# A change to a kernel

A Trainium2 kernel in raw Bass. Each change is traced through the code before it is run; then its result is given, and at the end why.

## The inputs

From the reference program:

~~~python
kernel_name = 'mk_vit_tower_cls_d2_tok_img1024_r4_af2195'
~~~

The reference program's inputs, by name, type and shape:

~~~text
x: float32 [32, 3, 96, 96]
cls_tok: float32 [1, 1, 256]
L0_tok_W: float32 [768, 256]
L0_tok_b: float32 [256]
L0_attn_Wq: float32 [256, 256]
L0_attn_bq: float32 [256]
L0_attn_Wk: float32 [256, 256]
L0_attn_bk: float32 [256]
L0_attn_Wv: float32 [256, 256]
L0_attn_bv: float32 [256]
L0_attn_dist_emb: float32 [511, 16]
L0_attn_Wo: float32 [256, 256]
L0_attn_bo: float32 [256]
L0_attn_ln_gamma: float32 [256]
L0_attn_ln_beta: float32 [256]
L0_ffn_ln1_g: float32 [256]
L0_ffn_ln1_b: float32 [256]
L0_ffn_ln2_g: float32 [256]
L0_ffn_ln2_b: float32 [256]
L0_ffn_Wq: float32 [256, 256]
L0_ffn_bq: float32 [256]
L0_ffn_Wk: float32 [256, 256]
L0_ffn_bk: float32 [256]
L0_ffn_Wv: float32 [256, 256]
L0_ffn_bv: float32 [256]
L0_ffn_Wo: float32 [256, 256]
L0_ffn_bo: float32 [256]
L0_ffn_Wr: float32 [256, 8]
L0_ffn_br: float32 [8]
L0_ffn_e_w1: float32 [8, 256, 1024]
L0_ffn_e_b1: float32 [8, 1024]
L0_ffn_e_w2: float32 [8, 1024, 256]
L0_ffn_e_b2: float32 [8, 256]
L1_attn_Wq: float32 [256, 256]
L1_attn_bq: float32 [256]
L1_attn_Wk: float32 [256, 256]
L1_attn_bk: float32 [256]
L1_attn_Wv: float32 [256, 256]
L1_attn_bv: float32 [256]
L1_attn_Wo: float32 [256, 256]
L1_attn_bo: float32 [256]
L1_attn_m: float32 [16]
L1_ffn_qw: float32 [256, 256]
L1_ffn_qb: float32 [256]
L1_ffn_kw: float32 [256, 64]
L1_ffn_kb: float32 [64]
L1_ffn_vw: float32 [256, 64]
L1_ffn_vb: float32 [64]
L1_ffn_ow: float32 [256, 256]
L1_ffn_ob: float32 [256]
L1_ffn_gate_w: float32 [256, 8]
L1_ffn_w1: float32 [8, 256, 512]
L1_ffn_w2: float32 [8, 512, 256]
L1_ffn_norm1_w: float32 [256]
L1_ffn_norm2_w: float32 [256]
~~~

## The kernel

This version passes the check below. Parts that the changes do not touch are left out, as marked.

~~~python
from contextlib import ExitStack
import numpy as np
import concourse.bass as bass
from concourse import mybir
F32 = mybir.dt.float32
I32, U32 = mybir.dt.int32, mybir.dt.uint32
ALU = mybir.AluOpType
ACT = mybir.ActivationFunctionType
AX = mybir.AxisListType
IMAGES, PER = 32, 3
GROUPS = -(-IMAGES // PER)
PATCH, SIDE = 16, 6
SEQ = SIDE * SIDE + 1
TOK = PER * SEQ
E, HEADS, HD = 256, 16, 16
CT = E // 128
# ... lines 17 to 24 left out
EXPERTS = 8
# ... lines 26 to 39 left out
COLS = ["a_bq", "a_bk", "a_bv", "f_g1", "f_b1", "f_g2", "f_b2", "f_bq", "f_bk", "f_bv",
        "g_qb", "g_kb", "g_vb", "l_m"]
MATS = ["a_Wq", "a_Wk", "a_Wv", "a_Wo", "f_Wq", "f_Wk", "f_Wv", "f_Wo", "l_Wq", "l_Wk", "l_Wv",
        "l_Wo", "g_Wq", "g_Wk", "g_Wv", "g_Wo"]
def build_tower(nc, A):
    ctx = ExitStack()
    with ctx:
        def sb(name, shape, dtype=F32):
            return ctx.enter_context(nc.sbuf_tensor("sb_" + name, shape, dtype))
        def sem(name):
            return ctx.enter_context(nc.semaphore(name))
        bank = [ctx.enter_context(nc.psum_tensor(f"bank{i}", [128, 512], F32)) for i in range(8)]
# ... lines 52 to 57 left out
        before = sb("before", [TOK, TOK])
# ... lines 59 to 89 left out
        LOGITS = sb("LOGITS", [TOK, GROUPS, EXPERTS])
# ... lines 91 to 103 left out
        w_dn = [sb(f"w_dn{i}", [128, F0 // 128 * E]) for i in range(2)]
        up3, dn3 = (H_all, SRC_all[:, F1 * CT:]), (SRC_all, SRC_all)
        mid_flat = sb("mid", [128, 2 * REL * HEADS + 2 * HS])
        mid = mid_flat[:, 0:F0 // 128 * TILE].rearrange("p (f t) -> p f t", t=TILE)
        X_dram = nc.dram_tensor("X_dram", [GROUPS * TOK + TILE, E], F32, kind="Internal").ap()
        SUM_dram = nc.dram_tensor("SUM_dram", [GROUPS * TOK + TILE, E], F32, kind="Internal").ap()
        LIST_dram = [nc.dram_tensor(f"LIST_dram{i}", [EXPERTS * SLOTS[i], 2], F32, kind="Internal").ap()
                     for i in range(2)]
        rel_scratch = {n: nc.dram_tensor("scratch_" + n, [2, TOK, REL * HEADS], F32, kind="Internal").ap()
                       for n in ("q", "k")}
        def of_group(t, g, width=E):
            return t[:, bass.ds(g * width, width)]
        DVE_LINKS = {"rel": 10, "causal": 7, "gqa": 8}
# ... lines 117 to 126 stand in the diff
                    xin=[TOK, E], h0=[TOK, E], res=[TOK, E], hold=[TOK, E], work=[TOK, E], work2=[TOK, E],
                    xT=[128, CT, TOK], qT=[128, CT, TOK], kT=[128, CT, TOK], qM=[128, CT, PER, TOK],
                    kB=[128, CT, TOK, HC], vB=[TOK, PER, E], sc=[TOK, HS], pr=[TOK, HS],
                    mx=[TOK, HEADS], sm=[TOK, HEADS], pT=[128, CHUNKS, TOK], cx=[SEQ, PER, E],
                    cT=[128, CT, TOK], st=[TOK, 6], mv=[TOK, 2], va=[TOK, 2], rs=[TOK, 2],
                    st2=[TOK, 6], mv2=[TOK, 2], va2=[TOK, 1], rs2=[TOK, 1]).items():
                L[n] = sb(f"{tag}_{n}", shape)
            L["x3"] = L["pT"][:].rearrange("p t q -> p (t q)").rearrange("p (c j r k) -> p c j (r k)", c=CT, j=PER, r=HPC)
            for n in ("x3", "xin", "xT_psum", "xT", "qk_psum", "v_psum", "qT", "kT", "qM", "kB", "vB", "s_psum",
                      "shifted", "exped", "probs", "pT_psum", "pT", "c_psum", "cx", "cT_psum", "cT", "o_psum",
                      "stat", "rstd", "stat2", "rstd2", "in2", "bias_in", "done", "dve", "pool"):
                if (tag, n) not in (("rel", "in2"), ("causal", "qT")):
                    L["s_" + n] = sem(f"{tag}_{n}")
            return L
        a1 = attention("rel", bank[0:4])
        a2 = attention("causal", bank[4:8])
# ... lines 143 to 149 stand in the diff
        y_flat = a1["qM"][:].rearrange("p c j t -> p (c j t)")
        y_sum, y_rows = y_flat[:, 0:E], y_flat[:, E:2 * E]
        patches = SRC_all[:, 0:PK * TOK].rearrange("p (k t) -> p k t", t=TOK)
        qe = mid_flat[0:TOK, 0:2 * REL * HEADS].rearrange("p (i r) -> p i r", i=2)
        relb = mid_flat[0:TOK, 2 * REL * HEADS:2 * REL * HEADS + 2 * HS].rearrange("p (i r) -> p i r", i=2)
        nT = sb("nT", [128, CT, TOK])
        gT = sb("gT", [128, CT, TOK])
        ln = dict(b=bank[0:4])
        kb_flat = a1["kB"][:].rearrange("p c t h -> p (c t h)")
        ln.update(xin=a1["xin"], hold=a1["hold"], xT=a1["xT"], q=a1["vB"], qT=a1["qT"], cT=a1["cT"],
                           sq=a1["sc"][:, 0:2 * E].rearrange("p (i e) -> p i e", i=2),
                           km=kb_flat[0:TOK, 0:PER * E].rearrange("p (j e) -> p j e", j=PER),
                           kv=kb_flat[:, PER * E:2 * PER * E].rearrange("p (c j d) -> p c j d", c=CT, j=PER))
# ... lines 163 to 165 left out
        for n in ("stat", "rstd", "xin", "xT_psum", "xT", "qkv_psum", "qkv", "squares", "norm2", "norm", "qn",
# ... lines 167 to 180 left out
        s_nT_psum = sem("s_nT_psum")
# ... lines 182 to 185 left out
        s_gT_psum = sem("s_gT_psum")
# ... lines 187 to 299 left out
        def load_expert(eng, M, e, b):
            up, down = (A["e_w1"], A["e_w2"]) if M is m0 else (A["g_w1"], A["g_w2"])
            for dst, src in ((up_of(M, b)[:, 0:CT * M["width"]], up), (down_of(M, b)[:, 0:M["nf"] * E], down)):
                eng.dma_start(dst, src[bass.ds(e, 1)].rearrange("o p n -> p (o n)")).then_inc(s_weights[b], 16)
# ... lines 304 to 309 left out
        def _(sp):
            def load(pairs, done):
                for dst, src in pairs:
                    sp.dma_start(dst, src).then_inc(done, 16)
            def send_relative(n):
                for i, way in enumerate(("q", "k")):
                    sp.wait_ge(s_qe, 6 * n + 3 * i + 3)
                    dst = rel_scratch[way][0]
                    sp.dma_start(dst, qe[:, i, :]).then_inc(s_qe_out[i], 16)
                for i, way in enumerate(("q", "k")):
                    sp.wait_ge(s_qe_out[i], 16 * (n + 1))
                    src = rel_scratch[way]
                    wide = REL * HEADS
                    for j in range(PER):
                        at = src.offset + j * SEQ * wide + (SEQ - 1) * HEADS
# ... lines 325 to 328 left out
                        dst = relb[j * SEQ:(j + 1) * SEQ, i, :]
                        if way == "k":
                            dst = dst.rearrange("p (r h) -> p r h", h=HEADS)
                        sp.dma_start(dst, bass.AP(tensor=src.tensor, offset=at, ap=ap)).then_inc(s_rel_in, 16)
            def relative_block(n, last=False):
                if not last:
                    sp.wait_ge(s_tok, n + 1)
                    at = bass.ds(n + 1, 1)
                    sp.dma_start(patches, A["xT"][at].rearrange("o p k t -> p (o k) t")).then_inc(s_patch, 16)
                send_relative(n)
            sp.dma_start(patches, A["xT"][0]).then_inc(s_patch, 16)
# ... lines 340 to 367 left out
            sp.dma_start(groups_of(H, 0, 1), sum_rows(0, 1)).then_inc(s_back[0], 16)
            sp.dma_start(groups_of(H, 1, GROUPS), sum_rows(1, GROUPS)).then_inc(s_back[1], 16)
            load_expert(sp, m1, 0, 0)
            load_expert(sp, m1, 1, 1)
            lists(m1)
            for k, (lo, hi) in enumerate(SPANS):
                sp.dma_start(groups_of(SRC, lo, hi), sum_rows(lo, hi)).then_inc(s_back[2 + k], 16)
            for lo, hi in SPANS:
                sp.wait_ge(s_fin, hi)
                sp.dma_start(A["out"][:, lo * E:hi * E], H[:, lo * E:hi * E]).then_inc(s_out, 16)
            sp.wait_ge(s_out, 16 * len(SPANS))
        @block.tensor
        def _(pe):
# ... lines 381 to 387 stand in the diff
                pe.wait_ge(L["s_xT"], L["at"] + n + 1)
                for w, dst in (("q", L["b"][1]), ("k", L["b"][2])):
                    for m in range(CT):
                        for c in range(CT):
                            last = nc.tensor.matmul(dst[:, m * TOK:(m + 1) * TOK],
                                                    mat(f"{p}_W{w}", c, m * 128, (m + 1) * 128), L["xT"][:, c, :],
                                                    start=(c == 0), stop=(c == CT - 1))
                last.then_inc(L["s_qk_psum"], 1)
            def project_values(L, n, p):
                pe.wait_ge(L["s_x3"], L["at"] + n + 1)
                for j in range(PER):
                    dst = (L["b"][0][0:TOK, j * E:(j + 1) * E] if j < 2 else L["b"][3][0:TOK, 0:E])
                    for c in range(CT):
                        last = nc.tensor.matmul(dst, L["x3"][:, c, j, :], mat(f"{p}_Wv", c), start=(c == 0), stop=(c == CT - 1))
                last.then_inc(L["s_v_psum"], 1)
            def scores(L, n):
                pe.wait_ge(L["s_qM"], L["at"] + n + 1)
                for c in range(CT):
                    pe.wait_ge(L["s_kB"], CT * (L["at"] + n) + c + 1)
                    for b, (lo, hi) in enumerate(((0, K0), (K0, SEQ))):
                        dst = L["b"][1 + b][0:TOK, 0:(hi - lo) * HEADS].rearrange("p (k h) -> p k h", h=HEADS)
                        for j in range(PER):
                            last = nc.tensor.matmul(dst[:, :, c * HC:(c + 1) * HC], L["qM"][:, c, j, :],
# ... lines 411 to 414 left out
            def transpose_probs(L, n):
                pe.wait_ge(L["s_probs"], L["at"] + n + 1)
                for t in range(CHUNKS):
                    w = min(HPC * SEQ, HS - t * HPC * SEQ)
                    dst = L["b"][0 if t < 3 else 3][0:w, (t % 3) * TOK:(t % 3 + 1) * TOK]
                    last = nc.tensor.transpose(dst, L["pr"][:, t * HPC * SEQ:t * HPC * SEQ + w], ident[0:TOK, 0:TOK])
                last.then_inc(L["s_pT_psum"], 1)
            def contexts(L, n):
                pe.wait_ge(L["s_pT"], L["at"] + n + 1)
                for j in range(PER):
                    dst = L["b"][1][0:SEQ, j * E:(j + 1) * E] if j < 2 else L["b"][2][0:SEQ, 0:E]
                    for t in range(CHUNKS):
                        h = min(HPC, HEADS - t * HPC)
                        at = t * HPC * HD
                        last = nc.tensor.matmul(dst[:, at:at + h * HD],
# ... lines 430 to 442 left out
            def output(L, n, p):
                pe.wait_ge(L["s_cT"], L["at"] + n + 1)
                for c in range(CT):
                    last = nc.tensor.matmul(L["b"][3][0:TOK, 0:E], L["cT"][:, c, :], mat(f"{p}_Wo", c),
                                            start=(c == 0), stop=(c == CT - 1))
                last.then_inc(L["s_o_psum"], 1)
# ... lines 449 to 456 left out
            def distances(n):
                for i, (x, table) in enumerate(((a1["qT"], relq), (a1["kT"], relk))):
                    for part in range(3):
                        u = 3 * i + part
                        lo, hi = REL_CUTS[part], REL_CUTS[part + 1]
                        if u == 0:
                            pe.wait_ge(a1["s_qT"], n + 1)
                        if u == 1:
                            pe.wait_ge(a1["s_kT"], CT * (n + 1))
                        if u >= 2:
                            pe.wait_ge(s_qe, 6 * n + u - 1)
                        dst = a1["b"][1 + u % 2][0:TOK, 0:(hi - lo) * HEADS]
                        dst = dst.rearrange("p (r h) -> p r h", h=HEADS)
                        for c in range(CT):
                            last = nc.tensor.matmul(dst[:, :, c * HC:(c + 1) * HC], x[:, c, :],
# ... lines 472 to 481 stand in the diff
                pe.wait_ge(s_T, n + 1)
                for c in range(CT):
                    last = nc.tensor.matmul(logits_psum, dstT[:, c, :], w[:, c, :],
                                            start=(c == 0), stop=(c == CT - 1))
                last.then_inc(s_logit, 1)
            def rank(M, part):
                lo, hi = PARTS[part]
                pe.wait_ge(M["s_chosen"], part + 1)
                def flat(x):
                    return x[:, lo:hi, :].rearrange("p g e -> p (g e)")
                dst = bank[0][0:TOK, lo * EXPERTS:hi * EXPERTS]
                nc.tensor.matmul(dst, before[:, :], flat(tmp8[1]), start=True, stop=False)
                last = nc.tensor.matmul(dst, ones[:, :], flat(tmp8[2]), start=False, stop=True)
                if part:
                    dst = bank[0][0:TOK, hi * EXPERTS:(hi + 1) * EXPERTS]
                    nc.tensor.matmul(dst, ones[:, :], flat(tmp8[1]), start=True, stop=False)
                    last = nc.tensor.matmul(dst, ones[:, :], flat(tmp8[2]), start=False, stop=True)
                last.then_inc(M["s_rank_psum"], 1)
            def first_layer(n, causal=True, last=False):
# ... lines 501 to 505 left out
                project_values(a1, n, "a")
                if causal:
                    project(a2, m, "f")
                    project_values(a2, m, "f")
                    scores(a2, m)
                pe.wait_ge(s_qe, 6 * n + 6)
                scores(a1, n)
                if not last:
                    embed(n + 1)
                if causal:
                    transpose_probs(a2, m)
                    contexts(a2, m)
                    transpose_ctx(a2, m)
                transpose_probs(a1, n)
                if causal:
                    output(a2, m, "f")
                contexts(a1, n)
                if not last:
# ... lines 524 to 530 stand in the diff
                if causal:
                    router(logits0_psum, m, s_nT, nT, wr0, s_log)
            pe.wait_ge(s_wtok, 16)
            embed(0, first=True)
            pe.wait_ge(s_const, 16 * N_CONST)
            transpose_in(a1, 0)
            project(a1, 0, "a")
            first_layer(0, causal=False)
            pe.wait_ge(s_rest, 16 * N_REST)
            with pe.Fori(1, GROUPS - 1) as n:
                first_layer(n)
            first_layer(GROUPS - 1, last=True)
            m = GROUPS - 1
            transpose_in(a2, m)
            project(a2, m, "f")
            rank(m0, 0)
            project_values(a2, m, "f")
            scores(a2, m)
            transpose_probs(a2, m)
# ... lines 550 to 556 stand in the diff
                pe.wait_ge(M["s_plan"], 1)
                def down(u, f, b):
                    pe.wait_ge(M["s_act"], RING + u * nf + f + 1)
                    return nc.tensor.matmul(bank[5][:, 0:E], mid[:, f, :], down_of(M, b)[:, f * E:(f + 1) * E],
                                            start=(f == 0), stop=(f == nf - 1))
                def tail(u, b):
                    down(u, nf - 2, b)
                    down(u, nf - 1, b).then_inc(M["s_down"], 1)
                def tile(i, b, e, t, parity, u):
                    pe.wait_ge(M["s_x_rows"], 16 * (u + 1))
                    carry_pe(bank[4])
                    pe.wait_ge(M["s_x_T"], u + 1)
                    carry_pe(bank[4])
                    for c in range(CT):
                        last = nc.tensor.transpose(bank[4][:, c * TILE:(c + 1) * TILE],
# ... lines 572 to 577 left out
                    for f in range(nf):
                        pe.wait_ge(M["s_act"], RING + u * nf + f - 3)
                        for c in range(CT):
                            at = c * width + f * 128
                            last = nc.tensor.matmul(bank[f % RING][:, 0:TILE], up_of(M, b)[:, at:at + 128], x_T[:, c, :],
# ... lines 583 to 594 left out
            def cos_block_1(n, first=False):
                if not first:
                    pe.wait_ge(ln["s_done"], n)
                pe.wait_ge(ln["s_xin"], n + 1)
                for c in range(CT):
                    last = nc.tensor.transpose(ln["b"][0][:, c * TOK:(c + 1) * TOK], ln["xin"][:, c * 128:(c + 1) * 128],
                                               ident[0:TOK, 0:TOK])
                last.then_inc(ln["s_xT_psum"], 1)
            def cos_block_2(n):
                pe.wait_ge(ln["s_xT"], n + 1)
                for i, w in enumerate("qkv"):
                    for c in range(CT):
                        last = nc.tensor.matmul(ln["b"][1 + i][0:TOK, 0:E], ln["xT"][:, c, :], mat(f"l_W{w}", c),
# ... lines 608 to 621 left out
                last.then_inc(ln["s_kv_psum"], 1)
            def cos_block_4(n):
                pe.wait_ge(ln["s_qT"], n + 1)
                pe.wait_ge(ln["s_kv"], n + 1)
                for c in range(CT):
                    for j in range(PER):
                        at = c * TOK + j * SEQ
                        last = nc.tensor.matmul(ln["b"][3][:, at:at + SEQ], ln["kv"][:, c, j, :],
                                                ln["qT"][:, c, j * SEQ:(j + 1) * SEQ], start=True, stop=True)
                last.then_inc(ln["s_cT_psum"], 1)
            def cos_block_5(n):
                pe.wait_ge(ln["s_cT"], n + 1)
                for c in range(CT):
# ... lines 635 to 669 stand in the diff
            cos_block_2(0)
            second_layer(0, gqa=False)
            with pe.Fori(1, GROUPS - 1) as n:
                second_layer(n)
# ... lines 674 to 686 stand in the diff
        @block.scalar
# ... lines 688 to 703 stand in the diff
                last.then_inc(L["s_xT"], 1)
                for c in range(CT):
                    last = nc.scalar.activation(
                        L["x3"][:, c].rearrange("p j (r k) -> p j r k", r=HPC),
                        src[:, c * TOK:(c + 1) * TOK].rearrange("p (j k) -> p j k", k=SEQ)[:, :, None, :]
                        .to_broadcast([128, PER, HPC, SEQ]), ACT.Identity,
                        bias=col(p + "_b1", c), scale=col(p + "_g1", c))
                last.then_inc(L["s_x3"], 1)
            def own_rows(L):
                blocks = L["qM"][:].rearrange("p c j (i k) -> p c (j i) k", k=SEQ)
                return blocks[:, :, 0:PER * PER:PER + 1, :]
            def queries_keys(L, n, bq, bk):
                act.wait_ge(L["s_qk_psum"], L["at"] + n + 1)
                if L is a1:
                    for c in range(CT):
                        last = nc.scalar.activation(L["qT"][:, c, :], L["b"][1][:, c * TOK:(c + 1) * TOK], ACT.Identity,
                                                    bias=col(bq, c))
                    last.then_inc(L["s_qT"], 1)
                for c in range(CT):
                    nc.scalar.activation(L["kT"][:, c, :], L["b"][2][:, c * TOK:(c + 1) * TOK], ACT.Identity,
                                         bias=col(bk, c)).then_inc(L["s_kT"], 1)
                if L is not a1:
                    for c in range(CT):
                        last = nc.scalar.activation(own_rows(L)[:, c],
                                                    L["b"][1][:, c * TOK:(c + 1) * TOK].rearrange("p (j k) -> p j k", k=SEQ),
                                                    ACT.Identity, bias=col(bq, c))
                    last.then_inc(L["s_qM"], 1)
            def spread_queries(L, n):
                act.wait_ge(L["s_qT"], n + 1)
                nc.scalar.activation(own_rows(L), L["qT"][:].rearrange("p c (j k) -> p c j k", k=SEQ), ACT.Copy)\
                    .then_inc(L["s_qM"], 1)
            def exps(L, n):
                act.wait_ge(L["s_shifted"], L["at"] + n + 1)
                nc.scalar.activation(L["pr"][:].rearrange("p (h k) -> p k h", h=HEADS),
                                     L["sc"][:].rearrange("p (k h) -> p k h", h=HEADS), ACT.Exp, scale=HD ** -0.5)\
                    .then_inc(L["s_exped"], 1)
            def probs_T(L, n):
                act.wait_ge(L["s_pT_psum"], L["at"] + n + 1)
                full = HPC * SEQ
                nc.scalar.activation(L["pT"][0:full, 0:3, :].rearrange("p t q -> p (t q)"), L["b"][0][0:full, 0:3 * TOK], ACT.Copy)
                nc.scalar.activation(L["pT"][0:full, 3:5, :].rearrange("p t q -> p (t q)"), L["b"][3][0:full, 0:2 * TOK], ACT.Copy)
                nc.scalar.activation(L["pT"][0:SEQ, 5, :], L["b"][3][0:SEQ, 2 * TOK:3 * TOK], ACT.Copy)\
                    .then_inc(L["s_pT"], 1)
            def ctx_out(L, n):
                act.wait_ge(L["s_c_psum"], L["at"] + n + 1)
                nc.scalar.activation(L["cx"][:, 0:2, :].rearrange("p j e -> p (j e)"), L["b"][1][0:SEQ, 0:2 * E], ACT.Copy)
                nc.scalar.activation(L["cx"][:, 2, :], L["b"][2][0:SEQ, 0:E], ACT.Copy).then_inc(L["s_cx"], 1)
            def ctx_T(L, n, bv):
                act.wait_ge(L["s_cT_psum"], L["at"] + n + 1)
                for c in range(CT):
                    last = nc.scalar.activation(L["cT"][:, c, :], L["b"][0][:, c * TOK:(c + 1) * TOK], ACT.Identity,
                                                bias=col(bv, c))
                last.then_inc(L["s_cT"], 1)
            def distances(n):
                for i in range(2):
                    for part in range(3):
# ... lines 760 to 762 left out
                        nc.scalar.activation(qe[:, i, lo * HEADS:hi * HEADS],
                                             a1["b"][1 + u % 2][0:TOK, 0:(hi - lo) * HEADS], ACT.Copy)\
                            .then_inc(s_qe, 1)
            def normed_T(n, first=False):
                act.wait_ge(s_nT_psum, n + 1)
# ... lines 768 to 771 left out
                act.wait_ge(a2["s_in2"], n + 1)
                act.dma_start(X_dram[bass.ds(n * TOK, TOK)], a2["work2"][:]).then_inc(s_rows, 16)
# ... lines 774 to 777 left out
            def first_layer(n, causal=True, last=False):
                m = n - 1
                queries_keys(a1, n, "a_bq", "a_bk")
                distances(n)
                spread_queries(a1, n)
                if causal:
                    copy_scaled(a2, m, "f")
                    queries_keys(a2, m, "f_bq", "f_bk")
                    exps(a2, m)
                    probs_T(a2, m)
                exps(a1, n)
                if causal:
                    ctx_out(a2, m)
                    ctx_T(a2, m, "f_bv")
                probs_T(a1, n)
# ... lines 793 to 795 left out
                ctx_T(a1, n, "a_bv")
# ... lines 797 to 815 left out
            queries_keys(a2, m, "f_bq", "f_bk")
            exps(a2, m)
            probs_T(a2, m)
            ctx_out(a2, m)
            ctx_T(a2, m, "f_bv")
            normed_T(m)
            gate_exps(1)
            def gelus(M, norm, bias):
# ... lines 824 to 826 left out
                def tile(i, b, e, t, parity, u):
# ... lines 828 to 830 left out
                    for c in range(CT):
                        kw = dict(bias=col("f_b2", c), scale=col("f_g2", c)) if norm else {}
                        last = nc.scalar.activation(x_T[:, c, :], bank[4][:, c * TILE:(c + 1) * TILE],
                                                    ACT.Identity if norm else ACT.Copy, **kw)
                    last.then_inc(M["s_x_T"], 1)
                    for f in range(nf):
                        act.wait_ge(M["s_up"], u * nf + f + 1)
                        kw = dict(bias=b_up[b][:, f:f + 1]) if bias else {}
                        nc.scalar.activation(mid[:, f, :], bank[f % RING][:, 0:TILE], ACT.Gelu, **kw)\
# ... lines 840 to 858 left out
            def cos_1(n):
                act.wait_ge(ln["s_xT_psum"], n + 1)
                nc.scalar.activation(ln["xT"][:].rearrange("p c t -> p (c t)"), ln["b"][0][:, 0:CT * TOK], ACT.Copy)\
                    .then_inc(ln["s_xT"], 1)
            def cos_2(n):
                act.wait_ge(ln["s_qkv"], n + 1)
                nc.scalar.activation(ln["sq"][:], ln["q"][:, 0:2, :], ACT.Square).then_inc(ln["s_squares"], 1)
            def cos_3(n):
                act.wait_ge(ln["s_qT_psum"], n + 1)
                nc.scalar.activation(ln["qT"][:].rearrange("p c t -> p (c t)"), ln["b"][0][:, 0:CT * TOK], ACT.Copy)\
                    .then_inc(ln["s_qT"], 1)
            def cos_4(n):
                act.wait_ge(ln["s_cT_psum"], n + 1)
                nc.scalar.activation(ln["cT"][:].rearrange("p c t -> p (c t)"), ln["b"][3][:, 0:CT * TOK], ACT.Copy)\
# ... lines 873 to 901 stand in the diff
            cos_2(0)
            second_layer(0, gqa=False)
            with act.Fori(1, GROUPS - 1) as n:
                second_layer(n)
            second_layer(GROUPS - 1, last=True)
            def sigmoid_exps(part):
                lo, hi = PARTS[part]
                act.wait_ge(s_glg, hi + 1)
                nc.scalar.activation(tmp8[0][:, lo:hi, :], LOGITS[:, lo:hi, :], ACT.Exp, scale=-1.0)\
# ... lines 911 to 917 stand in the diff
            ctx_T(a3, m, "g_vb")
            src_T(m)
            sigmoid_exps(1)
            gelus(m1, False, False)
        @block.vector
        def _(dve):
            link_no = {}
            def link(L, n, ins):
                k = link_no[L["tag"]] = link_no.get(L["tag"], 0) + 1
                ins.then_inc(L["s_dve"], 1)
                dve.wait_ge(L["s_dve"], L["dve_at"] + n * DVE_LINKS[L["tag"]] + k)
            def end_links(L):
# ... lines 930 to 942 left out
            def rel_norm(n):
                dve.wait_ge(a1["s_rstd"], n + 1)
                normed(a1["xin"][:], a1["h0"][:], a1["mv"][:, 0:1], a1["rs"][:, 0:1]).then_inc(a1["s_xin"], 1)
            def causal_pre(n, first=False):
# ... lines 947 to 951 left out
                normed(a2["xin"][:], of_group(H, n), a2["mv"][:, 0:1], a2["rs"][:, 1:2])
                normed(a2["res"][:], of_group(H, n), a2["mv"][:, 0:1], a2["rs"][:, 0:1]).then_inc(a2["s_xin"], 1)
            def keys(L, n):
                for c in range(CT):
                    dve.wait_ge(L["s_kT"], CT * (L["at"] + n) + c + 1)
                    nc.vector.tensor_tensor(
                        L["kB"][:, c], L["kT"][:, c, :, None].to_broadcast([128, TOK, HC]),
                        head_of_row[:, None, :].to_broadcast([128, TOK, HC]), ALU.mult).then_inc(L["s_kB"], 1)
            def values(L, n):
                dve.wait_ge(L["s_v_psum"], L["at"] + n + 1)
                for lo, hi, src in ((0, 2, L["b"][0]), (2, 3, L["b"][3])):
                    w = (hi - lo)
                    v = src[0:TOK, 0:w * E].rearrange("p (j h d) -> p j h d", j=w, h=HEADS)
                    m_ = third_of_head[:, None, :, None].to_broadcast([TOK, w, HEADS, HD])
                    last = nc.vector.tensor_tensor(L["vB"][:, lo:hi, :].rearrange("p j (h d) -> p j h d", h=HEADS),
                                                   v, m_, ALU.mult)
                last.then_inc(L["s_vB"], 1)
            def shift(L, n, extra):
                dve.wait_ge(L["s_s_psum"], L["at"] + n + 1)
                for b, (lo, hi) in enumerate(((0, K0), (K0, SEQ))):
                    s = L["b"][1 + b][0:TOK, 0:(hi - lo) * HEADS].rearrange("p (k h) -> p k h", h=HEADS)
                    o = L["sc"][:, lo * HEADS:hi * HEADS].rearrange("p (k h) -> p k h", h=HEADS)
                    if extra == "rel":
                        ins = nc.vector.tensor_tensor(o, s, relb[:, 0, lo * HEADS:hi * HEADS]
                                                      .rearrange("p (k h) -> p k h", h=HEADS), ALU.add)
                    elif extra == "causal":
                        ins = nc.vector.tensor_tensor(o, s, causal[:, lo:hi, None].to_broadcast(
                            [TOK, hi - lo, HEADS]), ALU.add)
                    else:
                        ins = nc.vector.tensor_copy(o, s)
                link(L, n, ins)
                link(L, n, nc.vector.tensor_reduce(L["mx"][:], L["sc"][:].rearrange("p (k h) -> p h k", h=HEADS),
                                                   AX.X, ALU.max))
                s = L["sc"][:].rearrange("p (k h) -> p k h", h=HEADS)
                nc.vector.tensor_tensor(s, s, L["mx"][:, None, :].to_broadcast([TOK, SEQ, HEADS]), ALU.subtract)\
                    .then_inc(L["s_shifted"], 1)
# ... lines 988 to 994 left out
            def rel_post(n):
# ... lines 996 to 1000 left out
                nc.vector.bn_aggr(a1["mv2"][:], a1["st2"][:]).then_inc(a1["s_stat2"], 1)
                dve.wait_ge(a1["s_rstd2"], n + 1)
                link(a1, n, normed(a1["work2"][:], a1["work"][:], a1["mv2"][:, 0:1], a1["rs2"][:, 0:1]))
                link(a1, n, nc.vector.tensor_tensor(a1["work2"][:], a1["work2"][:], row("a_g"), ALU.mult))
                nc.vector.tensor_tensor(of_group(H, n), a1["work2"][:], a1["hold"][:], ALU.add).then_inc(a1["s_done"], 1)
# ... lines 1006 to 1009 left out
            def gqa_pre(n, body):
# ... lines 1011 to 1017 left out
                normed(a3["xin"][:], of_group(H, n), a3["mv"][:, 0:1], a3["rs"][:, 0:1]).then_inc(a3["s_xin"], 1)
            def logits_in(n, s_in, s_done_, src, bias):
                dve.wait_ge(s_in, n + 1)
                dst = LOGITS[:].rearrange("p g e -> p (g e)")[:, bass.ds(n * EXPERTS, EXPERTS)]
                if bias:
                    nc.vector.tensor_tensor(dst, src, br0[:], ALU.add).then_inc(s_done_, 1)
                else:
                    nc.vector.tensor_copy(dst, src).then_inc(s_done_, 1)
            def causal_norm(n, first=False):
                link(a2, n, nc.vector.bn_stats(a2["st2"][:], a2["work"][:]))
                carry_dve()
                nc.vector.bn_aggr(a2["mv2"][:], a2["st2"][:]).then_inc(a2["s_stat2"], 1)
# ... lines 1030 to 1033 left out
                normed(a2["work2"][:], a2["work"][:], a2["mv2"][:, 0:1], a2["rs2"][:, 0:1]).then_inc(a2["s_in2"], 1)
                end_links(a2)
            def gqa_post(n):
# ... lines 1037 to 1042 left out
                nc.vector.scalar_tensor_tensor(a3["va2"][:], a3["mv2"][:, 0:1], a3["mv2"][:, 0:1], a3["mv2"][:, 1:2],
                                               ALU.mult, ALU.add).then_inc(a3["s_stat2"], 1)
                dve.wait_ge(a3["s_rstd2"], a3["at"] + n + 1)
                dve.wait_ge(s_rows, 32 * (GROUPS + n))
                nc.vector.scalar_tensor_tensor(a3["work2"][:], a3["work"][:], a3["rs2"][:, 0:1], row("g_n1"),
                                               ALU.mult, ALU.mult).then_inc(a3["s_in2"], 1)
            dve.wait_ge(s_const, 16 * N_CONST)
            def first_layer(n, causal=True, last=False):
# ... lines 1051 to 1053 left out
                keys(a1, n)
                values(a1, n)
                if causal:
                    keys(a2, m)
                    values(a2, m)
                    shift(a2, m, "causal")
                    normalise(a2, m)
                dve.wait_ge(s_relsum, n + 1)
                shift(a1, n, "rel")
# ... lines 1063 to 1071 left out
                if not last:
                    assert link_no["rel"] == DVE_LINKS["rel"] + 2
                    link_no["rel"] = 2
# ... lines 1075 to 1111 left out
            def choose1(part):
# ... lines 1113 to 1115 left out
                def pick(src, out):
                    mlink(nc.vector.tensor_reduce(of1(tmp1[0]), of(src), AX.X, ALU.max))
                    mlink(nc.vector.tensor_tensor(of(eq), of(src), wide(tmp1[0]), ALU.is_ge))
# ... lines 1119 to 1155 left out
            def list_entries(M, part):
# ... lines 1157 to 1164 left out
                rank = bank[0][0:TOK, lo * EXPERTS:hi * EXPERTS].rearrange("p (g e) -> p g e", e=EXPERTS)
# ... lines 1166 to 1176 left out
            def plan_tiles(M):
# ... lines 1178 to 1180 left out
                count = bank[0][0:1, n:n + EXPERTS]
# ... lines 1182 to 1212 left out
            keys(a2, m)
            values(a2, m)
            list_entries(m0, 0)
            shift(a2, m, "causal")
# ... lines 1217 to 1223 left out
            def weigh(M, bias):
                def out_of(u, b, e, t):
# ... lines 1226 to 1231 left out
                    src = bank[5][:, 0:E]
                    if bias:
                        nc.vector.tensor_tensor(y_sum[:], src, b_dn[b][:], ALU.add).then_inc(s_y_sum, 1)
                        dve.wait_ge(s_y_sum, u)
                        src = y_sum[:]
                    nc.vector.tensor_scalar(y_rows[:], src, lists_in[:, bass.ds(at + 1, 1)], None, ALU.mult)\
# ... lines 1238 to 1256 left out
            def cos_pre(n):
# ... lines 1258 to 1262 left out
                normed(ln["xin"][:], of_group(H, n), ln["mv"][:, 0:1], ln["rs"][:, 0:1]).then_inc(ln["s_xin"], 1)
            def cos_qkv(n):
                dve.wait_ge(ln["s_qkv_psum"], n + 1)
                for i, b in enumerate(("l_bq", "l_bk", "l_bv")):
                    last = nc.vector.tensor_tensor(ln["q"][:, i, :], ln["b"][1 + i][0:TOK, 0:E], row(b), ALU.add)
                last.then_inc(ln["s_qkv"], 1)
            def cos_lengths(n):
                dve.wait_ge(ln["s_squares"], n + 1)
                nc.vector.tensor_reduce(ln["ss"][:], ln["sq"][:].rearrange("p i (h d) -> p i h d", h=HEADS), AX.X, ALU.add)\
                    .then_inc(ln["s_dve"], 1)
                dve.wait_ge(ln["s_dve"], n * LN_LINKS + 2)
                nc.vector.tensor_scalar(ln["ss"][:], ln["ss"][:], EPS_A ** 2, None, ALU.max).then_inc(ln["s_norm2"], 1)
# ... lines 1275 to 1280 left out
                nc.vector.tensor_tensor(ln["km"][:], ln["q"][:, 1:2, :].to_broadcast([TOK, PER, E]),
                                        of_image[:, :, None].to_broadcast([TOK, PER, E]), ALU.mult)\
                    .then_inc(ln["s_km"], 1)
            def cos_kv(n):
                dve.wait_ge(ln["s_kv_psum"], n + 1)
                for c in range(CT):
                    last = nc.vector.scalar_tensor_tensor(
                        ln["kv"][:, c, :, :], ln["b"][1 + c][:, 0:PER * 128].rearrange("p (j d) -> p j d", j=PER),
                        inv_scale[:, 1, c:c + 1], same_head[:, None, :].to_broadcast([128, PER, 128]),
                        ALU.mult, ALU.mult)
                last.then_inc(ln["s_kv"], 1)
            def cos_post(n):
                dve.wait_ge(ln["s_o_psum"], n + 1)
# ... lines 1294 to 1323 stand in the diff
            cos_qkv(0)
            cos_lengths(0)
            dve.wait_ge(s_back[1], 16)
            second_layer(0, gqa=False)
            with dve.Fori(1, GROUPS - 1) as n:
                second_layer(n)
            second_layer(GROUPS - 1, last=True)
            m = GROUPS - 1
            choose1(0)
            keys(a3, m)
            values(a3, m)
            list_entries(m1, 0)
            shift(a3, m, "none")
            normalise(a3, m)
            gqa_post(m)
            logits_in(m, s_glog, s_glg, logits1_psum, False)
# ... lines 1340 to 1369 left out
        def _(pool):
# ... lines 1371 to 1384 left out
            def rel_biases(n, first=False):
                pool.wait_ge(a1["s_xin"], n + 1)
                nc.gpsimd.tensor_tensor(a1["res"][:], a1["xin"][:], row("a_bo"), ALU.add)
# ... lines 1388 to 1391 left out
            def rel_rstd2(n):
                pool.wait_ge(a1["s_stat2"], n + 1)
# ... lines 1394 to 1405 left out
            def causal_rstd2(n):
                pool.wait_ge(a2["s_stat2"], n + 1)
# ... lines 1408 to 1481 left out
            def first_layer(n, causal=True, last=False):
# ... lines 1483 to 1496 left out
                if not last:
                    assert link_no["rel"] == POOL_LINKS["rel"] + 1
                    link_no["rel"] = 1
# ... lines 1500 to 1527 left out
            def gqa_bias(n):
                pool.wait_ge(a3["s_xin"], a3["at"] + n + 1)
                nc.gpsimd.tensor_tensor(a3["hold"][:], a3["xin"][:], row("g_ob"), ALU.add).then_inc(a3["s_bias_in"], 1)
            def gqa_rstd2(n):
                pool.wait_ge(a3["s_stat2"], a3["at"] + n + 1)
                link(a3, n, nc.gpsimd.tensor_tensor(a3["rs"][:, 1:2], a3["va2"][:], eps[:, 2:3], ALU.add))
                pow_half(a3["rs2"][:], a3["rs"][:, 1:2]).then_inc(a3["s_rstd2"], 1)
            def second_layer(n, gqa=True, last=False):
                m = n - 1
                cos_inverse(n)
                if gqa:
                    gqa_bias(m)
                cos_bias(n, first=not gqa)
                if not last:
                    cos_rstd(n + 1)
                gqa_rstd(n, m if gqa else 0)
                if gqa:
                    gqa_rstd2(m)
                    assert link_no["gqa"] == POOL_LINKS["gqa"] + 1
                    link_no["gqa"] = 1
            cos_rstd(0)
            second_layer(0, gqa=False)
# ... lines 1550 to 1569 left out
def _layout(i):
# ... lines 1571 to 1576 left out
    a["xT"] = np.ascontiguousarray(xt.reshape(PK, 128, GROUPS, TOK).transpose(2, 1, 0, 3))
# ... lines 1578 to 1596 left out
    cols |= {"f_g1": i["L0_ffn_ln1_g"], "f_b1": i["L0_ffn_ln1_b"], "f_g2": i["L0_ffn_ln2_g"],
             "f_b2": i["L0_ffn_ln2_b"], "g_qb": i["L1_ffn_qb"], "g_kb": spread(i["L1_ffn_kb"]),
             "g_vb": spread(i["L1_ffn_vb"]), "l_m": np.repeat(i["L1_attn_m"], HD)}
    a["cols"] = np.stack([cols[n].reshape(CT, 128).T for n in COLS], 1)
    emb = i["L0_attn_dist_emb"]
    last = emb.shape[0] // 2
# ... lines 1603 to 1650 left out
~~~

## The check

Each version is built for the chip and then run in the instruction-level simulator with its race detector on. The run must end, and the outputs must be finite and agree with the reference within bounds. A version can fail by a data race, a semaphore race, a deadlock, NaN or inf, wrong values, a read of memory that it has not written, or a refusal by the build. The simulator fills memory that was never written with NaN and refuses most reads of bytes that still belong to an earlier tile.

## Change 1, to the kernel above

~~~diff
--- before.py
+++ after.py
@@ -117,10 +117,10 @@
         POOL_LINKS = {"rel": 2, "causal": 2, "gqa": 2}
         def attention(tag, banks, same_buffers=None):
             L = dict(tag=tag, b=banks, at=0, dve_at=0, pool_at=0)
-            L["in_bank"] = bank[6] if tag == "rel" else banks[0]
+            L["in_psum"] = (bank[6] if tag == "rel" else banks[0])[:, 0:CT * TOK]
             if same_buffers:
                 L.update(same_buffers)
-                L["tag"], L["at"] = tag, GROUPS
+                L["tag"], L["at"], L["in_psum"] = tag, GROUPS, bank[0][:, E:E + CT * TOK]
                 L["dve_at"], L["pool_at"] = (GROUPS * k[same_buffers["tag"]] for k in (DVE_LINKS, POOL_LINKS))
                 return L
             for n, shape in dict(
@@ -143,7 +143,7 @@
         a3 = attention("gqa", bank[4:8], same_buffers=a2)
         tokens_psum = bank[0][0:TOK, 0:E]
         logits0_psum = bank[5][0:TOK, 0:EXPERTS]
-        logits1_psum = bank[0][0:TOK, E:E + EXPERTS]
+        logits1_psum = bank[0][0:TOK, 480:480 + EXPERTS]
         s_zeroed = sem("s_zeroed")
         rows_flat = a1["kB"][:].rearrange("p c t h -> p (c t h)")
         x_rows = [[rows_flat[:, (2 * i + j) * E:(2 * i + j + 1) * E] for j in range(2)] for i in range(BUFS)]
@@ -381,7 +381,7 @@
             def transpose_in(L, n):
                 pe.wait_ge(L["s_xin"], L["at"] + n + 1)
                 for c in range(CT):
-                    last = nc.tensor.transpose(L["in_bank"][:, c * TOK:(c + 1) * TOK], L["xin"][:, c * 128:(c + 1) * 128],
+                    last = nc.tensor.transpose(L["in_psum"][:, c * TOK:(c + 1) * TOK], L["xin"][:, c * 128:(c + 1) * 128],
                                                ident[0:TOK, 0:TOK])
                 last.then_inc(L["s_xT_psum"], 1)
             def project(L, n, p):
@@ -472,10 +472,10 @@
                                                     table[:, lo:hi, :], start=(c == 0), stop=(c == CT - 1),
                                                     skip_group_check=True)
                         last.then_inc(s_qe_psum, 1)
-            def router_T(L, n, s_in, src, s_psum):
+            def router_T(L, dst, n, s_in, src, s_psum):
                 pe.wait_ge(s_in, L["at"] + n + 1)
                 for c in range(CT):
-                    last = nc.tensor.transpose(L["b"][0][:, c * TOK:(c + 1) * TOK], src[:, c * 128:(c + 1) * 128],
+                    last = nc.tensor.transpose(dst[:, c * TOK:(c + 1) * TOK], src[:, c * 128:(c + 1) * 128],
                                                ident[0:TOK, 0:TOK])
                 last.then_inc(s_psum, 1)
             def router(logits_psum, n, s_T, dstT, w, s_logit):
@@ -524,7 +524,7 @@
                     transpose_in(a1, n + 1)
                 transpose_ctx(a1, n)
                 if causal:
-                    router_T(a2, m, a2["s_in2"], a2["work2"], s_nT_psum)
+                    router_T(a2, bank[4], m, a2["s_in2"], a2["work2"], s_nT_psum)
                 output(a1, n, "a")
                 if not last:
                     project(a1, n + 1, "a")
@@ -550,7 +550,7 @@
             contexts(a2, m)
             transpose_ctx(a2, m)
             output(a2, m, "f")
-            router_T(a2, m, a2["s_in2"], a2["work2"], s_nT_psum)
+            router_T(a2, bank[4], m, a2["s_in2"], a2["work2"], s_nT_psum)
             router(logits0_psum, m, s_nT, nT, wr0, s_log)
             def experts(M):
                 nf, width = M["nf"], M["width"]
@@ -635,35 +635,34 @@
                     last = nc.tensor.matmul(ln["b"][0][0:TOK, 0:E], ln["cT"][:, c, :], mat("l_Wo", c),
                                             start=(c == 0), stop=(c == CT - 1))
                 last.then_inc(ln["s_o_psum"], 1)
-            def gqa_router_T(m):
-                pe.wait_ge(a3["s_x3"], a3["at"] + m + 2)
-                router_T(a3, m, a3["s_in2"], a3["work2"], s_gT_psum)
             def gqa_router(m):
+                router_T(a3, bank[0], m, a3["s_in2"], a3["work2"], s_gT_psum)
                 pe.wait_ge(s_glg, m + 1)
                 router(logits1_psum, m, s_gT, gT, wr1, s_glog)
             def second_layer(n, gqa=True, last=False):
                 m = n - 1
                 if gqa:
-                    project_values(a3, m, "g")
                     scores(a3, m)
                 cos_block_3(n)
+                cos_block_4(n)
                 if gqa:
                     transpose_probs(a3, m)
-                cos_block_4(n)
+                cos_block_5(n)
                 if gqa:
                     contexts(a3, m)
-                cos_block_5(n)
+                transpose_in(a3, n)
+                if not last:
+                    cos_block_1(n + 1)
                 if gqa:
                     transpose_ctx(a3, m)
-                    output(a3, m, "g")
-                if not last:
-                    cos_block_1(n + 1)
-                transpose_in(a3, n)
                 if not last:
                     cos_block_2(n + 1)
                 if gqa:
-                    gqa_router_T(m)
+                    output(a3, m, "g")
                 project(a3, n, "g")
+                if gqa:
+                    pe.wait_ge(a3["s_stat2"], a3["at"] + m + 1)
+                project_values(a3, n, "g")
                 if gqa:
                     gqa_router(m)
             cos_block_1(0, first=True)
@@ -674,13 +673,11 @@
             second_layer(GROUPS - 1, last=True)
             n = GROUPS - 1
             rank(m1, 0)
-            project_values(a3, n, "g")
             scores(a3, n)
             transpose_probs(a3, n)
             contexts(a3, n)
             transpose_ctx(a3, n)
             output(a3, n, "g")
-            router_T(a3, n, a3["s_in2"], a3["work2"], s_gT_psum)
             gqa_router(n)
             rank(m1, 1)
             experts(m1)
@@ -688,16 +685,16 @@
         def _(act):
             def copy_in(L, n):
                 act.wait_ge(L["s_xT_psum"], L["at"] + n + 1)
-                nc.scalar.activation(L["xT"][:].rearrange("p c t -> p (c t)"), L["in_bank"][:, 0:CT * TOK], ACT.Copy)\
+                nc.scalar.activation(L["xT"][:].rearrange("p c t -> p (c t)"), L["in_psum"], ACT.Copy)\
                     .then_inc(L["s_xT"], 1)
             def copy_three(L, n):
                 nc.scalar.activation(
                     L["x3"].rearrange("p c j (r k) -> p (c j) r k", r=HPC),
-                    L["in_bank"][:, 0:CT * TOK].rearrange("p (cj k) -> p cj k", k=SEQ)[:, :, None, :]
+                    L["in_psum"].rearrange("p (cj k) -> p cj k", k=SEQ)[:, :, None, :]
                     .to_broadcast([128, CT * PER, HPC, SEQ]), ACT.Copy).then_inc(L["s_x3"], 1)
             def copy_scaled(L, n, p):
                 act.wait_ge(L["s_xT_psum"], L["at"] + n + 1)
-                src = L["in_bank"][:, 0:CT * TOK]
+                src = L["in_psum"]
                 for c in range(CT):
                     last = nc.scalar.activation(L["xT"][:, c, :], src[:, c * TOK:(c + 1) * TOK], ACT.Identity,
                                                 bias=col(p + "_b1", c), scale=col(p + "_g1", c))
@@ -873,29 +870,29 @@
                     .then_inc(ln["s_cT"], 1)
             def src_T(n):
                 act.wait_ge(s_gT_psum, n + 1)
-                nc.scalar.activation(gT[:].rearrange("p c t -> p (c t)"), a3["b"][0][:, 0:CT * TOK], ACT.Copy)\
+                nc.scalar.activation(gT[:].rearrange("p c t -> p (c t)"), bank[0][:, 0:CT * TOK], ACT.Copy)\
                     .then_inc(s_gT, 1)
                 act.wait_ge(a3["s_in2"], a3["at"] + n + 1)
                 act.dma_start(X_dram[bass.ds(n * TOK, TOK)], a3["work2"][:]).then_inc(s_rows, 16)
                 act.dma_start(SUM_dram[bass.ds(n * TOK, TOK)], a3["work2"][:]).then_inc(s_rows, 16)
             def second_layer(n, gqa=True, last=False):
                 m = n - 1
-                if gqa:
-                    queries_keys(a3, m, "g_qb", "g_kb")
-                    exps(a3, m)
                 cos_3(n)
                 if gqa:
-                    probs_T(a3, m)
+                    exps(a3, m)
                 cos_4(n)
                 if gqa:
+                    probs_T(a3, m)
                     ctx_out(a3, m)
-                    ctx_T(a3, m, "g_vb")
                 if not last:
                     cos_1(n + 1)
                 copy_in(a3, n)
+                if gqa:
+                    ctx_T(a3, m, "g_vb")
                 copy_three(a3, n)
                 if not last:
                     cos_2(n + 1)
+                queries_keys(a3, n, "g_qb", "g_kb")
                 if gqa:
                     src_T(m)
             cos_1(0)
@@ -911,7 +908,6 @@
                     .then_inc(m1["s_exp"], 1)
             m = GROUPS - 1
             sigmoid_exps(0)
-            queries_keys(a3, m, "g_qb", "g_kb")
             exps(a3, m)
             probs_T(a3, m)
             ctx_out(a3, m)
@@ -1294,30 +1290,28 @@
                 dve.wait_ge(ln["s_bias_in"], n + 1)
                 nc.vector.tensor_tensor(of_group(H, n), ln["b"][0][0:TOK, 0:E], ln["hold"][:], ALU.add).then_inc(ln["s_done"], 1)
             dve.wait_ge(s_scale, 2)
-            def gqa_softmax(m):
-                keys(a3, m)
-                values(a3, m)
-                shift(a3, m, "none")
             def second_layer(n, gqa=True, last=False):
                 m = n - 1
                 if gqa:
-                    gqa_softmax(m)
+                    keys(a3, m)
+                    values(a3, m)
                 cos_norm(n)
                 if gqa:
+                    shift(a3, m, "none")
+                cos_kv(n)
+                if gqa:
                     normalise(a3, m)
-                cos_kv(n)
                 if not last:
                     cos_pre(n + 1)
                 cos_post(n)
                 gqa_pre(n, m if gqa else 0)
+                if not last:
+                    cos_qkv(n + 1)
+                    cos_lengths(n + 1)
                 if gqa:
                     gqa_post(m)
                     assert link_no["gqa"] == DVE_LINKS["gqa"] + 1
                     link_no["gqa"] = 1
-                if not last:
-                    cos_qkv(n + 1)
-                    cos_lengths(n + 1)
-                if gqa:
                     logits_in(m, s_glog, s_glg, logits1_psum, False)
             dve.sem_inc(s_glg, 1)
             cos_pre(0)
~~~

### Trace

1. Hunks in order.
- `in_bank` becomes the AP `in_psum`: rel is bank 6 `[0:222]`, causal is bank 4 `[0:222]`, gqa is bank 0 `[256:478]`.
- `logits1_psum` moves from bank 0 `[256:264]` to `[480:488]`.
- `transpose_in` writes `in_psum`. `router_T` takes a `dst`: bank 4 for a2, bank 0 for a3.
- The PE `second_layer` is reordered. `project_values(a3, n)` moves to the end of body n behind a wait on `s_stat2`. The wait `s_x3 >= at+m+2` is removed.
- The PE epilogue loses `project_values` and the separate `router_T`.
- ACT copies read `in_psum`, and `src_T` reads bank 0. `queries_keys(a3, n)` moves to the end of body n and leaves the epilogue.
- DVE: `shift` follows `cos_norm`, `normalise` follows `cos_kv`, and `cos_qkv`/`cos_lengths` precede `gqa_post`.

2. Shapes and legality. TOK = 3·37 = 111 and CT·TOK = 222, so 256+222 = 478, which is below 480, and 488 is below 512. The ranges `[0:256]`, `[256:478]` and `[480:488]` are disjoint within one 2 KiB bank. `L["in_psum"]` is already an AP; slicing it and calling `.rearrange` on it are both valid. `L.update(same_buffers)` copies a2's `in_psum`, but the next line overwrites it with the bank 0 slice. All uses are fp32, by PE, ACT and DVE only.

3. Orders of a middle body (m = n−1).
- PE: scores(m), c3(n), c4(n), probsT(m), c5(n), contexts(m), in(n), c1(n+1), ctxT(m), c2(n+1), output(m), project(n), wait stat2(m), values(n), router_T(m), router(m).
- ACT: cos_3(n), exps(m), cos_4(n), probs_T(m), ctx_out(m), cos_1(n+1), copy_in(n), ctx_T(m), copy_three(n), cos_2(n+1), queries_keys(n), src_T(m).
- DVE: keys(m), values(m), cos_norm(n), shift(m), cos_kv(n), normalise(m), cos_pre(n+1), cos_post(n), gqa_pre(n), cos_qkv(n+1), cos_lengths(n+1), gqa_post(m), logits_in(m).

4. Bank 0, where disjoint columns do not help: the Trainium skill's PSUM page says two engines on one bank and quadrant collide whatever the columns. `transpose_in(a3, n)` waits `s_xin >= 11+n+1`, which `gqa_pre(n)` raises after `cos_post(n)` on the DVE queue. `cos_post` reads bank 0 and is therefore finished. Could ACT's `copy_in(n)` read while PE runs `cos_block_1(n+1)` on `[0:222]`? ACT first runs `cos_1(n+1)`, which waits `ln["s_xT_psum"]`, raised by the last transpose of that block. In the last body that block is absent, and PE's next bank 0 write is `router_T`.

5. `copy_three(n)` reads bank 0 later, after `ctx_T(m)`. PE meanwhile writes banks 4, 1–3, 7, 5 and 6. Its next bank 0 write is `router_T(m)`, behind `project_values`, whose `pe.wait_ge(L["s_x3"], L["at"] + n + 1)` covers `copy_three(n)`. That replaces the removed wait with the same count, at+m+2 = at+n+1.

6. `router_T(m)` against DVE: `s_in2(m)` comes from `gqa_post(m)`, after `logits_in(m-1)` and `cos_post(n)` on DVE. `router` waits `s_gT`, so `src_T` has finished its bank 0 read. `logits_in(m)` then reads bank 0 while PE enters the next body. There `scores` waits `s_kB`, raised by `keys`, which follows `logits_in(m)` on DVE; `cos_block_3` comes behind that. The read is ordered.

7. Banks 4 and 7 in the early `project_values(n)`. Bank 4 was last read by `ctx_T(m)`; `output(m)` waited `s_cT`. Bank 7 is read by `gqa_post(m)` as o_psum, and its last statistic raises `s_stat2`; the new wait `at+m+1` is exactly that increment (n=1: 12; n=10: 21). The following writer is `transpose_probs` of the next body, behind `s_probs`, which DVE and the softmax chain reach only after `values`. No unread value is overwritten.

8. Banks 5 and 6: `project(n)` follows `transpose_ctx(m)`, which comes after the `s_cx` chain, so `ctx_out` has read them. Lines 430–442 are partly unseen, but `output(m)` waits `s_cT`, raised on ACT after `ctx_out`. `queries_keys(n)` reads both banks, and `scores` of the next body waits `s_qM`, its last write. `contexts(m)` follows the probabilities, hence `shift`'s reads.

9. SBUF. `x3` aliases `pT`. `copy_three(n)` follows `copy_in(n)`, which waits for `transpose_in(n)`, issued after `contexts(m)`; the skill's TensorE page says matmuls complete in program order, so pT is consumed. In reverse, `probs_T(n)` waits for transposes after `project_values(n)`. `kT` and `qM`: `queries_keys(n)` waits for `project(n)`, after `scores(m)`, which had waited `s_kB(m)`; both old readers are done. `vB(m)` is written after `s_v_psum(m)`, later than `contexts(m-1)`.

10. Can the three queues block?
- ACT `cos_3(n)` needs c3(n), which needs DVE `cos_norm` and `scores`; `keys(m)` is fed by the previous body's `queries_keys`.
- `shift(m)` needs `scores`, the first PE item. `exps` then serves `normalise`. c4 needs `cos_3` and `cos_kv`, neither behind `normalise`.
- c5 needs `cos_4`, and probsT needs `normalise`; both are reachable.
- The suspect is the stat2 wait: `gqa_post(m)` sits behind `cos_lengths(n+1)`, which needs ACT `cos_2(n+1)`. That needs `cos_qkv` from c2(n+1) plus `ctx_T`, `copy_in` and `copy_three`. All their PE producers precede the stat2 wait, as does `output(m)`.
- Pool's `gqa_rstd2(m)` needs only stat2 on top of unchanged work. The `s_rows` wait needs `src_T(m-1)`, from the previous body. No cycle appears.

11. Link counts. The gqa order was shift, normalise, gqa_pre, gqa_post and remains so; the assertion still follows `gqa_post`. The cosine links keep their order too. Pool's overwrite of `hold` for n stays behind `gqa_rstd2(m)`, hence behind the read that made stat2.

12. First body (n=0): DVE has run `gqa_pre(0)`, PE projects q, k and v of group 0, and ACT makes its qM and kT. Body 1 consumes m=0. Last body: n=10 produces q, k and v for group 10, so the epilogue's `scores(a3, 10)` has its inputs and the removed calls leave no gap. No count is doubled.

13. Epilogue bank 0: `rank(m1, 0)` puts ranks in `[0:…]`, and `router_T(10)` now overwrites `[0:222]`. DVE runs `list_entries(m1, 0)` before `shift`, `normalise` and `gqa_post(10)`, whose `s_in2` gates `router_T`. `list_entries` reads `lo:hi` of its own part. `rank(m1, 1)` rewrites its part with `start=True` and also the count columns used by `plan_tiles`; it waits for part 1's choice, after `logits_in(10)`. Lines 1157–1212 are partly unseen, but nothing printed rereads part 0's PSUM. `sigmoid_exps(0)` waits for logits of body 10, already issued.

14. Accumulation bits: each group in bank 0 is closed before another transpose or `start=True` touches the bank, and a clear removes bits rather than data, so neighbouring inputs stay readable.

15. Forecast. No fault follows from the printed lines. The riskiest new access is `copy_three(a3, n)` reading bank 0 beside PE's later `router_T`, closed by the `s_x3` wait inside `project_values`; next is bank 7, closed by the `s_stat2` wait. The remaining doubt lies in omitted lines. The version is expected to pass.

Verdict before the run: it passes the check (chance of passing: 86 in 100).

### Result

The version passed the check.

## Why change 1 passed

A near version failed with a data race:

~~~text
PsumBankConflict: PSUM bank conflict (core 0): PE WRITE(bank0) and the earlier Activation READ(bank0) both use PSUM bank 0, partitions 0-31, and nothing orders them: the earlier instruction is Activation instruction #716 and engine PE is only synchronized with Activation instructions through #715.
Prior Instruction I-4832 : ACT Activation wait:S[cos_xT_psum]>=2 out=[dt.float32@sb_rel_xT_set:[[222, 128], [1, 222]]] in=[dt.float32@bank0_set:[[512, 128], [1, 222]], 0, 1, 0] func=ActivationFunctionType.Copy  update:S[cos_xT]++1
[cut]
~~~

From that version to this one:

~~~diff
--- before.py
+++ after.py
@@ -651,7 +651,7 @@
                 if gqa:
                     contexts(a3, m)
+                transpose_in(a3, n)
                 if not last:
                     cos_block_1(n + 1)
-                transpose_in(a3, n)
                 if gqa:
                     transpose_ctx(a3, m)
~~~

Change 1 puts group n's input transpose in bank 0, columns 256 to 477. That bank already holds the cosine block's transpose in columns 0 to 221. The Trainium skill's PSUM page makes the bank and quadrant the unit of conflict, so disjoint columns protect nothing.

The new PE order has `transpose_in(a3, n)` and then `cos_block_1(n + 1)`, both on one queue. ACT's `cos_1(n + 1)` reads only after `act.wait_ge(ln["s_xT_psum"], n + 1)`, which the last transpose of `cos_block_1` raises. Both PE writes are then complete. `copy_in` and `copy_three` come later on ACT, and PE's next bank 0 write sits behind the `s_x3` wait in `project_values`.

The near version had the two calls swapped. Its message names the ACT read with `S[cos_xT_psum]>=2`, which is `cos_1(1)` in body 0. The PE write is cut off, but it must be `transpose_in(a3, 0)`: in the near order it is PE's only bank 0 write between `cos_block_1(1)` and `cos_block_2(1)`, whose `pe.wait_ge(ln["s_xT"], n + 1)` orders PE behind this read. That call waits only for DVE's `s_xin`, and nothing ties it to this ACT read: PE was synchronized only through #715, and the read is #716.

The passing kernel also ran `cos_block_1` first. There `L["in_bank"]` for a3 was bank 4, a different bank.

The trace in hindsight. The forecast was right. Step 4 decided it: it applied the bank rule and cited the `ln["s_xT_psum"]` wait. Of ACT's reads it asked only whether `copy_in(n)` could meet `cos_block_1(n+1)`. The near fault is the opposite pair, the `cos_1` read against the `transpose_in` write, which the trace never names. Its step 3 order and step 4 wait do close that pair.

The recounts hold: 256+222 = 478, and the `s_stat2` waits are 12 and 21. Steps 7, 8 and 13 lean partly on left-out lines (the o_psum read in `gqa_post`, `transpose_ctx`, `PARTS`, the list code). The pass settles those doubts for the simulator's check; no run on the chip is shown.

To carry over. When a PSUM tile moves into a bank that another block shares, check every other engine's read of that bank against each PE write issued after the data it reads. Disjoint columns do not help, and swapping two PE calls can remove the only ordering.
